# A change to a kernel

A Trainium2 kernel in raw Bass. Each change is traced through the code before it is run; then its result is given, and at the end why.

## The inputs

From the reference program:

~~~python
kernel_name = 'mk_gnn_preln_d2_gnn_r8_7c23f2'
~~~

The reference program's inputs, by name, type and shape:

~~~text
x: float32 [1250, 512]
src: int32 [20000]
dst: int32 [20000]
edge_attr_64: float32 [20000, 64]
L0_gnn_eps: float32 []
L0_gnn_W1: float32 [512, 1024]
L0_gnn_b1: float32 [1024]
L0_gnn_g1: float32 [1024]
L0_gnn_be1: float32 [1024]
L0_gnn_W2: float32 [1024, 512]
L0_gnn_b2: float32 [512]
L0_gnn_g2: float32 [512]
L0_gnn_be2: float32 [512]
L1_gnn_W1: float32 [1088, 512]
L1_gnn_b1: float32 [512]
L1_gnn_W2: float32 [512, 512]
L1_gnn_b2: float32 [512]
L1_gnn_W3: float32 [1024, 512]
L1_gnn_b3: float32 [512]
L1_gnn_W4: float32 [512, 512]
L1_gnn_b4: float32 [512]
L1_gnn_gamma: float32 [512]
L1_gnn_beta: float32 [512]
~~~

## The kernel

This version passes the check below. Parts that the changes do not touch are left out, as marked.

~~~python
from contextlib import ExitStack
import concourse.bass as bass
from concourse import mybir
ALU = mybir.AluOpType
ACT = mybir.ActivationFunctionType
F32 = mybir.dt.float32
F32R = mybir.dt.float32r
F16 = mybir.dt.float16
I16 = mybir.dt.int16
I32 = mybir.dt.int32
AX = mybir.AxisListType
P = 128
NODES, DIM, HID0, EDGE_DIM = 1250, 512, 1024, 64
EDGES = 20000
NT = -(-NODES // P)
NP = NT * P
KD = DIM // P
# ... lines 18 to 27 left out
KEYS = NT * DW
# ... lines 29 to 33 left out
PW = 2 * P
EDGE_PAIRS = -(-EDGES // PW)
LAST = (EDGE_PAIRS - 1) // 2
SLOTS = 4
BLOCKS = 4
BW = NP // BLOCKS
LN_EPS = BN_EPS = 1e-5
Z_MAX = 20.0
SQ_SCALE = 2.0 ** 33
SQ_BACK = 2.0 ** -66
BN_PIECES = [(b * BW, min((b + 1) * BW, NODES)) for b in range(BLOCKS)]
LN_GROUPS = [(a, min(a + 3, NT)) for a in range(0, NT, 3)]
LG = len(LN_GROUPS)
FILLS = [(a, min(a + 4, NT)) for a in range(0, NT, 4)]
# ... lines 48 to 54 stand in the diff
    with ctx:
        place = [nc.sbuf_base + (-nc.sbuf_base) % 64]
        def sb(name, shape, dt=F32, at=None):
            size = 2 if dt in (F16, I16) else 4
            for n in shape[1:]:
                size *= n
            if at is None:
                at = place[0]
                place[0] += size + (-size) % 32
            return nc.alloc_sbuf_tensor_at(name, shape, dt, offset=at), at + size + (-size) % 32
        X, _ = sb("x_nodes", [P, NT, DIM])
        h_at = place[0]
        H, agg_at = sb("h_nodes", [P, NT, DIM])
        AGG, _ = sb("agg_nodes", [P, NT, DIM])
        t1_at = place[0]
        T1, _ = sb("act_t", [P, KD, NP])
        h1t_at = place[0]
        H1T, _ = sb("hidden_t", [P, KH, NP])
        wa_at = place[0]
        WA, wb_at = sb("weights_a", [P, 2 * KD, DIM])
        WB, w2_at = sb("weights_b", [P, 2 * KD, DIM])
        WA0 = WA[:, :, :].rearrange("p (k h) n -> p k (h n)", k=KD)
        UPAIRS = KD // 2
        W2_HI, _ = sb("w2_hi", [P, KD, DIM], F32R)
        W2_LO, _ = sb("w2_lo", [P, KD, DIM], F32R)
        WE_HI, _ = sb("we_hi", [P, DIM], F32R)
        WE_LO, w2_end = sb("we_lo", [P, DIM], F32R)
        b2_at = place[0]
        B2_R, _ = sb("b2_parts", [P, DIM], F32R)
        ONES_R, _ = sb("ones", [P, P], F32R)
        rows_at = place[0]
        ROWS, _ = sb("rows", [P, 5, DIM])
        IDENT, _ = sb("ident", [P, P])
        SRC, _ = sb("src", [P, TILES], I32)
        DST, _ = sb("dst", [P, TILES], I32)
        REL_G, _ = sb("dst_in_group", [P, TILES])
        FROM_LOW, _ = sb("from_low", [P, GROUPS])
        BELOW_LOW, _ = sb("below_low", [P, GROUPS])
        RANGE, _ = sb("tile_range", [1, R_WORDS * GROUPS], I32)
        MIN_ROW, _ = sb("lowest_row", [1, HALVES * GROUPS], I32)
        ANY, _ = sb("any_more", [1, HALVES + 1], I32)
        ONEHOT, _ = sb("onehot", [P, 2, 2, P], F32R)
        XHOT_R, _ = sb("onehot_extra_r", [P, 2, P], F32R)
        COLS, _ = sb("cols", [P, NCOLS])
        STATS, _ = sb("stats", [P, NT, 12])
        BSTATS, _ = sb("bn_stats", [P, KH, 6 * BLOCKS])
        MV, _ = sb("bn_mean_var", [P, KH, 2])
        LN_MV, _ = sb("ln_mean_var", [P, NT, 2])
        NBIAS, _ = sb("ln_bias", [P, NT])
        RSTD, _ = sb("rstd", [P, NT])
        TMP, _ = sb("tmp", [P, 5, NT])
        SCALE, _ = sb("bn_scale", [P, KH])
        SHIFT, _ = sb("bn_shift", [P, KH])
        EPS1, _ = sb("eps1", [P, 1])
        CONST, _ = sb("consts", [P, 2])
        PLACE, _ = sb("partition", [P, 1])
        iota_at = place[0]
        IOTA, _ = sb("iota", [P, NP])
        W4, at = sb("w4", [P, KD, DIM], at=iota_at)
        XWORK_0, at = sb("mish3_work_0", [P, 2, BW], at=at)
        XWORK_1, _ = sb("mish3_work_1", [P, 2, BW], at=b2_at)
        XWORK = (XWORK_0[:, :, :], XWORK_1[:, :, :])
        assert max(place[0], at) <= nc.sbuf_usable_end
        DST_G, at = sb("dst_groups", [GROUPS, GROUP * P], I32, at=t1_at)
        RNG_G, at = sb("range_groups", [GROUPS, R_WORDS], I32, at=at)
        LOHI, at = sb("lowest_highest", [GROUPS, 2], I32, at=at)
        LOW2, at = sb("lowest_of_half", [GROUPS, HALVES], at=at)
        SPREAD, at = sb("lowest_on_diagonal", [GROUPS, GROUPS, HALVES], at=at)
        HIGH2, at = sb("highest_of_half", [GROUPS, HALVES], I32, at=at)
        MULTI, at = sb("past_window", [GROUPS, 1], I32, at=at)
        SPAN, at = sb("span", [GROUPS, HALVES], at=at)
        PASSED, at = sb("stretches_passed", [GROUPS, HALVES, MORE_MAX], at=at)
        NEG_DW, at = sb("minus_stretches", [P, MORE_MAX + 1], at=at)
        RANGES_I, at = sb("ranges_int", [P, GROUPS, R_WORDS], I32, at=at)
        RANGES, at = sb("ranges", [P, GROUPS, R_WORDS], at=at)
        WINDOW, at = sb("in_window", [P, GROUPS], at=at)
        DSTF, at = sb("dst_f", [P, TILES], at=at)
        NEXT_G, at = sb("in_next_g", [P, TILES], at=at)
        SRC_I, at = sb("src_parts_int", [P, 2, TILES], I32, at=at)
        SRC_F, at = sb("src_parts", [P, 2, TILES], at=at)
        KEY, at = sb("key", [P, TILES], at=at)
        NEG_KEY, at = sb("minus_key", [P, TILES], at=at)
        NEG_LO, at = sb("minus_src_low", [P, TILES], at=at)
        WIDE_KEY, at = sb("wide_key", [P, TILES], at=at)
        REL_MIN, at = sb("dst_from_lowest", [P, TILES], at=at)
        assert at <= h1t_at
        LO_F, HI_F = SRC_F[:, 0, :], SRC_F[:, 1, :]
        COUNTS, at = sb("edge_counts", [P, NT, AW], I16, at=h1t_at)
        A_LO, at = sb("counts_lo", [P, 2, NP], F32R, at=at)
        assert at <= h1t_at + 4 * KH * NP
        KHOT, at = sb("key_onehot", [P, SLOT, MADE, KEYS], F16, at=wa_at)
        SHOT, at = sb("src_onehot", [P, SLOT, MADE, P], F16, at=at)
        ABS_D, at = sb("distances", [P, 2, KEYS + P], F16, at=at)
        HOTS_A, at = sb("both_onehots", [P, SLOT, KEYS + P], F16, at=at)
        XKHOT, at = sb("key_onehot_extra", [P, 2, KEYS], F16, at=at)
        XSHOT, at = sb("src_onehot_extra", [P, 2, P], F16, at=at)
        IOTA_H, at = sb("iota_half", [P, KEYS], F16, at=at)
        IOTA_K, at = sb("iota_wide_key", [P, NT, DW], at=at)
        assert at <= w2_end
        A_HI, at = sb("counts_hi", [P, 2, NP], F32R, at=wb_at)
        DIAG, at = sb("counts_diagonal", [P, 2, P], at=at)
        assert at <= w2_at
        H0_HI, _ = sb("h0_hi", [P, NT, DIM], F32R, at=agg_at)
        H0_LO, _ = sb("h0_lo", [P, NT, DIM], F32R, at=h_at)
        W2_RAW, WE_RAW = AGG[:, 0:KD, :], AGG[:, KD, :]
        W01_LO, _ = sb("w01_lo", [P, KD, HID0], F32R, at=wa_at)
        W01_HI, at = sb("w01_hi", [P, KD, HID0], F32R, at=w2_at)
        assert at <= w2_end
        W02_LO, _ = sb("w02_lo", [P, KH, DIM], F32R, at=wb_at)
        W02_HI, at = sb("w02_hi", [P, KH, DIM], F32R, at=agg_at)
        assert at <= t1_at
        Z0_HI, _ = sb("z0_t_hi", [P, KD, NP], F32R, at=t1_at)
# ... lines 167 to 170 left out
        H1_LO, _ = sb("hidden_lo", [P, KH, NP], F32R, at=h1t_at)
# ... lines 172 to 175 left out
        HT_HI, _ = sb("h_t_hi", [P, KD, NP], F32R, at=t1_at)
        HT_LO, _ = sb("h_t_lo", [P, KD, NP], F32R, at=h1t_at + 4 * KD * NP)
        W1_LO, _ = sb("w1_lo", [P, 2 * KD, DIM], F32R, at=wa_at)
        W1_HI, _ = sb("w1_hi", [P, 2 * KD, DIM], F32R, at=wb_at)
        PST, _ = sb("p_stage", [P, NT, DIM], at=h1t_at)
        EA, at = sb("mish1_work", [P, KD, PW], at=t1_at)
        EB, at = sb("mish2_work", [P, 2, DIM], at=at)
        HF, at = sb("h_full", [P, KD, PW], at=at)
        MSG, at = sb("message", [P, 2, DIM], at=at)
        MSG_HI, at = sb("message_hi", [P, 2, DIM], F32R, at=at)
        assert at <= h1t_at
        GP, at = sb("gather_pq", [P, 2 * SLOTS, DIM], at=h1t_at)
        AT_RAW, at = sb("edge_attr", [P, 2, PW], at=at)
        AT_R, at = sb("edge_attr_parts", [P, 2, PW], F32R, at=at)
        assert at <= h1t_at + 4 * KD * NP
        H_HI, at = sb("h_hi", [P, 2, KD, PW], F32R, at=h1t_at + 4 * KD * NP)
# ... lines 192 to 205 stand in the diff
        Z1v = Z1[:, :, :].rearrange("p b (c e) -> p (b c) e", c=2)
        p_tab = nc.dram_tensor("p_table", [NP, DIM], F32)
        q_tab = nc.dram_tensor("q_table", [NP, DIM], F32)
        r_tab = nc.dram_tensor("range_table", [GROUPS, R_WORDS], I32)
        def sem(name):
# ... lines 211 to 217 stand in the diff
            ("range_out", "range_in", "ranges_in", "range_ready"))
        pool_const, dve_const, dve_chain = (sem(n) for n in ("pool_const", "dve_const", "dve_chain"))
        var_ready, std_ready, h_ready = (sem(n) for n in ("var_ready", "std_ready", "h_ready"))
        src_ready, key_ready, src_hot, key_hot, hot_act, distance_made = (sem(n) for n in
            ("src_ready", "key_ready", "src_hot", "key_hot", "hot_act", "distance_made"))
        counted, counts_added, x_added, h0_hi, h0_lo = (sem(n) for n in
            ("counted", "counts_added", "x_added", "h0_hi", "h0_lo"))
        diag_made, a_raw, a_hi, a_raw_lo, a_lo, z0_part = (sem(n) for n in
            ("diagonal_made", "a_raw_hi_made", "a_hi_made", "a_raw_lo_made", "a_lo_made", "z0_part"))
        norm_done, scale_ready, drow_in, r2_moved, rows_in = (sem(n) for n in
            ("norm_done", "scale_ready", "drow_in", "r2_moved", "rows_in"))
        gat1 = [sem(f"gathered1_{j}") for j in range(SLOTS)]
# ... lines 230 to 237 stand in the diff
            ("w01_hi_made", "w01_lo_made", "w02_hi_made", "w02_lo_made", "w1_hi_made", "w1_lo_made"))
        z0_hi, z0_lo, h1_hi, h1_lo, ht_hi, ht_lo = (sem(n) for n in
            ("z0_hi_made", "z0_lo_made", "h1_hi_made", "h1_lo_made", "ht_hi_made", "ht_lo_made"))
        q_moved, p_stored, q_stored = sem("q_moved"), sem("p_stored"), sem("q_stored")
        attr_in = [sem(f"attr_in{j}") for j in range(2)]
        attr_hi, attr_ready = sem("attr_hi"), sem("attr_ready")
# ... lines 244 to 249 left out
        u_bias, u_exp, u_cut, u_sq, u_ln, u_r, u_ready = (sem(n) for n in
# ... lines 251 to 254 left out
        def range_words(row, word, n):
            return RANGE[0:1, bass.ds(R_WORDS * row + word, n)]
        def live(s):
            return not isinstance(s, int) or 0 <= s < EDGE_PAIRS
        def after(s, first):
# ... lines 260 to 266 stand in the diff
        VAR_LN3 = VAR_LN2 + FN
        SUMS1 = 1
        EDGE_GROUPS = -(-EDGE_PAIRS // 2)
# ... lines 270 to 276 left out
        Z0_READY = (7, 7, 10, 12)
        MM_1 = 0
# ... lines 279 to 284 stand in the diff
            sp.dma_start(DST_G[:, :], dst_rows.rearrange("(g t) e -> g (t e)", t=GROUP)).then_inc(drow_in, 16)
            sp.dma_start(SRC[:, :], src_cols).then_inc(idx_in, 16)
            sp.dma_start(DST[:, :], dst_cols).then_inc(idx_in, 16)
            for g, (a, b) in enumerate(LN_GROUPS):
                sp.dma_start(X[:, a:b, :], x[a * P:b * P, :].rearrange("(t p) d -> p t d", p=P)).then_inc(x_in[g], 16)
            sp.dma_start(COLS[:, :], cols).then_inc(small_in, 16)
# ... lines 291 to 303 left out
            sp.dma_start(ROWS[:, :, :], rows.partition_broadcast(P)).then_inc(rows_in, 16)
            sp.dma_start(WA[:, :, :], w1[0:2 * DIM, :].rearrange("(k p) n -> p k n", p=P)).then_inc(w1_in, 16)
            sp.wait_ge(mm_done, MM_PQ)
            sp.dma_start(W2_RAW, w2.rearrange("(k p) n -> p k n", p=P)).then_inc(split_in, 16)
            for half in range(2):
                sp.dma_start(WE_RAW[EDGE_DIM * half:EDGE_DIM * (half + 1), :], w1[2 * DIM:, :]).then_inc(split_in, 16)
# ... lines 310 to 315 stand in the diff
            for nt in range(NT):
                sp.wait_ge(q_moved, nt + 1)
                sp.dma_start(q_tab[nt * P:(nt + 1) * P, :], AGG[:, nt, :]).then_inc(q_stored, 16)
            def attributes(i, pairs=2):
                for j in range(pairs):
# ... lines 321 to 331 stand in the diff
            sp.dma_start(W4[:, :, :], w4.rearrange("(k p) n -> p k n", p=P)).then_inc(w4_in, 16)
            for nt in range(NT):
                n = min(P, NODES - nt * P)
                sp.wait_ge(out_ready, nt + 1)
                sp.dma_start(out[nt * P:nt * P + n, :], H[0:n, nt, :]).then_inc(out_stored, 16)
            sp.wait_ge(out_stored, 16 * NT)
        @block.gpsimd
        def _(pool):
# ... lines 340 to 349 left out
            nc.gpsimd.affine_select(out=IDENT[:, :], in_=IDENT[:, :], compare_op=ALU.not_equal, fill=1.0,
                                    base=0, pattern=[[-1, P]], channel_multiplier=1).then_inc(pool_const, 1)
# ... lines 352 to 388 left out
            def gather_q(s):
                j = s % SLOTS
                pool.wait_ge(gat1[j], 64 * (s // SLOTS) + 32)
                for k in range(2):
                    nc.gpsimd.indirect_dma_start(
                        GP[:, 2 * j + k, :], None, q_tab[:, :],
                        bass.IndirectOffsetOnAxis(ap=DST[:, 2 * s + k:2 * s + k + 1], axis=0),
                        compute_op=ALU.add).then_inc(gat1[j], 16)
# ... lines 397 to 402 stand in the diff
            for s in range(SLOTS, EDGE_PAIRS):
# ... lines 404 to 415 stand in the diff
            pe.reg_mov(extras, 1)
            more = pe.alloc_register("pe_more")
            def load_extra(row):
                pe.load(more, range_words(row, R_EXTRA, 1))
                return pe.snap(more, min_val=0, max_val=NT - 1)
            def load_more(row, half):
                pe.load(more, range_words(row, R_MORE + half, 1))
                return pe.snap(more, min_val=0, max_val=MORE_MAX)
            def segment_sum(bank, hots, rows):
                for j, (hot, row) in enumerate(zip(hots, rows)):
                    mm = pe.matmul(bank, hot, row, start=(j == 0), stop=(j == len(hots) - 1))
# ... lines 427 to 495 left out
            def transpose_node(source, nt, moved):
                fill([source[:, nt, c * P:(c + 1) * P] for c in range(KD)], (moved, nt + 1))
# ... lines 498 to 537 left out
            def pq(part, nt, moved, base):
# ... lines 539 to 541 left out
                for k in range(KD):
                    for a, w in ((HT_LO, W1_HI), (HT_HI, W1_LO), (HT_HI, W1_HI)):
                        mm = pe.matmul(Z2[:, 2 * part + nt % 2, :], a[:, k, nt * P:(nt + 1) * P], w[:, KD * part + k, :],
# ... lines 545 to 549 left out
            for nt in range(NT):
                pq(0, nt, mm_moved, FREE + MM_PQ)
                if nt + 2 < NT:
                    ht(nt + 2)
# ... lines 554 to 561 stand in the diff
                    if after(s, 1):
                        pe.wait_ge(h_full[b], s)
# ... lines 564 to 569 left out
                    for c in (2 * b, 2 * b + 1):
                        for w in (WE_HI, WE_LO):
                            mm = pe.matmul(Z1v[:, c, :], w[:, c * P:(c + 1) * P], AT_R[:, j, :],
                                           skip_group_check=True, start=False, stop=(w is WE_LO and c == 2 * b + 1))
                mm.then_inc(z1_done, 1)
            def z2(s, j, k):
                at, e = Z2[:, 2 * j + k, :], slice(k * P, (k + 1) * P)
# ... lines 577 to 582 stand in the diff
                    pe.matmul(at, H_HI[:, j, c, e], W2_LO[:, c, :], start=False, stop=False)
                    pe.matmul(at, H_HI[:, j, c, e], W2_HI[:, c, :], start=False, stop=False)
                if k == 0:
                    pe.wait_ge(h_lo, s + 1)
                for c in range(KD):
                    mm = pe.matmul(at, H_LO[:, j, c, e], W2_HI[:, c, :], start=False, stop=(c == KD - 1))
# ... lines 589 to 591 left out
            def segment1(s, j, last):
                pe.wait_ge(msg_lo, s + 1)
                for n, row in enumerate(MSG_ROWS):
                    mm = pe.matmul(SEG[:, 0, :], ONEHOT[:, j, n // 2, :], row, start=(j == 0 and n == 0), stop=(last and n == 3))
# ... lines 596 to 614 left out
            with pe.Fori(1, EDGE_PAIRS // SLOTS) as i:
                for j in range(SLOTS):
                    edge_step(SLOTS * i + j, j, 64 * (i + 1), 2 * i + (j - 4) // 2)
            for s in range(EDGE_PAIRS - EDGE_PAIRS % SLOTS, EDGE_PAIRS + 4):
                edge_step(s, s % SLOTS, 64 * (s // SLOTS + 1), (s - 4) // 2)
# ... lines 620 to 644 stand in the diff
                    mm = pe.matmul(SEG[:, nt % 2, :], UT[:, k, nt * P:(nt + 1) * P], W4[:, k, :],
                                   start=(k == 0), stop=(k == KD - 1))
                mm.then_inc(y_done, 1)
        @block.scalar
        def _(act):
            def normalise(target, source, func, base, done):
                for g, (a, b) in enumerate(LN_GROUPS):
# ... lines 652 to 655 left out
                    for nt in range(a, b):
                        nc.scalar.activation(target[:, nt, :], source[:, nt, :], func, bias=NBIAS[:, nt:nt + 1],
                                             scale=RSTD[:, nt:nt + 1]).then_inc(done, 1)
            ln_groups = [0]
            def move_hi_node(target, nt, base, done, scale=1.0):
                act.wait_ge(tr_done, base + nt + 1)
                nc.scalar.mul(target[:, :, nt * P:(nt + 1) * P],
                              TR[:, (base + nt) % 4, :].rearrange("p (c e) -> p c e", c=KD), scale).then_inc(done, 1)
            def move_hi(target, base, done, scale=1.0):
                for nt in range(NT):
                    move_hi_node(target, nt, base, done, scale)
            def move_product(base, target, on, bias, var, apply_at):
                def std(o):
                    act.wait_ge(var_ready, var + o + 1)
                    nc.scalar.activation(TMP[:, 3, o:o + 1], MV[:, o, 1:2], ACT.Sqrt, bias=CONST[:, 1:2]).then_inc(std_ready, 1)
                def apply(o):
                    act.wait_ge(bn_ready, var - VAR_BN1 + o + 1)
                    nc.scalar.activation(target[:, o, :], target[:, o, :], ACT.Relu, bias=SHIFT[:, o:o + 1],
                                         scale=SCALE[:, o:o + 1]).then_inc(bn_applied, 1)
                for o in range(on):
                    for b in range(BLOCKS):
                        act.wait_ge(mm_done, base + BLOCKS * o + b + 1)
                        nc.scalar.activation(target[:, o, b * BW:(b + 1) * BW], Z2[:, b, 0:BW], ACT.Identity,
                                             bias=COLS[:, bias + o:bias + o + 1]).then_inc(mm_moved, 1)
# ... lines 680 to 784 left out
            def normalise_2(nt):
                if nt % 4 == 0:
                    act.wait_ge(scale_ready, LG + nt // 4 + 1)
                nc.scalar.activation(H[:, nt, :], X[:, nt, :], ACT.Relu, bias=NBIAS[:, nt:nt + 1],
                                     scale=RSTD[:, nt:nt + 1]).then_inc(h_ready, 1)
# ... lines 790 to 796 left out
            for nt in range(NT):
# ... lines 798 to 803 left out
                    w1_high(KD + nt)
                if nt > 0:
# ... lines 806 to 811 stand in the diff
                if after(s, 1):
                    act.wait_ge(h_full[1], s)
                nc.scalar.activation(EA[:, :, :], Z1v[:, :, :], ACT.Exp).then_inc(a_exp, 1)
            def sq1(s):
                act.wait_ge(a_exp, s + 1)
                nc.scalar.activation(EA[:, :, :], EA[:, :, :], ACT.Square, bias=SQ_SCALE, scale=SQ_SCALE).then_inc(a_sq, 1)
# ... lines 818 to 862 left out
            with act.Fori(1, LAST - 1) as i:
                for j in range(2):
                    edge_step(2 * i + j, j, 16 * (i + 2))
# ... lines 866 to 887 stand in the diff
            chain = [0]
            def link(ins):
                chain[0] += 1
                ins.then_inc(dve_chain, 1)
                dve.wait_ge(dve_chain, chain[0])
# ... lines 893 to 910 left out
            def batch_norm(source, on, gamma, beta, base, var, between=None):
                for o in range(on):
# ... lines 913 to 919 left out
                    dve.wait_ge(dve_chain, chain[0])
# ... lines 921 to 923 left out
                    link(nc.vector.reciprocal(TMP[:, 0, c], TMP[:, 3, c]))
                    link(nc.vector.tensor_tensor(SCALE[:, c], TMP[:, 0, c], COLS[:, gamma + o:gamma + o + 1], ALU.mult))
                    link(nc.vector.tensor_tensor(TMP[:, 1, c], MV[:, o, 0:1], SCALE[:, c], ALU.mult))
                    nc.vector.tensor_tensor(SHIFT[:, c], COLS[:, beta + o:beta + o + 1], TMP[:, 1, c], ALU.subtract).then_inc(bn_ready, 1)
            def move_lo(target, high, base, high_made, done, scale=1.0):
                for nt in range(NT):
                    dve.wait_ge(high_made, nt + 1)
                    at = slice(nt * P, (nt + 1) * P)
                    nc.vector.scalar_tensor_tensor(target[:, :, at], TR[:, (base + nt) % 4, :].rearrange("p (c e) -> p c e", c=KD),
                                                   scale, high[:, :, at].bitcast(F32), ALU.mult, ALU.subtract).then_inc(done, 1)
            range_regs = [[dve.alloc_register(f"dve_range{n}_{j}") for j in range(2 * HALVES)] for n in range(SLOT)]
            def load_range(n, row):
                dve.load(range_regs[n][:R_USED], range_words(row, R_LOW, R_USED))
            def load_stretch(n, row):
                dve.load(range_regs[n][:HALVES], MIN_ROW[0:1, HALVES * row:HALVES * (row + 1)])
            def low_tile(n):
                return dve.snap(range_regs[n][R_LOW], min_val=0, max_val=NT - 1)
            def make_hots(hots, rel, tile, past=0):
                for j, at in enumerate(hots):
# ... lines 943 to 946 left out
            def add_sums(n, row, bank):
                next_tile = dve.snap(range_regs[n][R_NEXT], min_val=0, max_val=NT - 1)
                for nt, where in ((low_tile(n), FROM_LOW), (next_tile, BELOW_LOW)):
                    at = node_tile(nt)
                    ins = nc.vector.scalar_tensor_tensor(at, bank, where[:, bass.ds(row, 1)], at, ALU.mult, ALU.add)
                return ins
            def sums_extra(n, rel, tile, hots, bank, added):
                past = dve.snap(range_regs[n][R_EXTRA], min_val=0, max_val=NT - 1)
                with dve.If(past > 0):
                    low = low_tile(n)
                    with dve.Fori(0, past) as k:
# ... lines 958 to 965 left out
                        nc.vector.tensor_tensor(node_tile(nt), node_tile(nt), bank, ALU.add).then_inc(xagg_done, 1)
# ... lines 967 to 970 left out
                dve.wait_ge(xagg_done, extra)
# ... lines 972 to 978 stand in the diff
            link(nc.vector.memset(RNG_G[:, :], 0))
            dve.wait_ge(drow_in, 16)
            def for_tables(step):
                for ins in step(RNG_G, LOHI, MULTI):
                    ins.then_inc(dve_chain, 1)
                    chain[0] += 1
# ... lines 985 to 1191 left out
            for q, (a, b) in enumerate(FILLS):
# ... lines 1193 to 1196 left out
                for nt in range(a, b):
                    nc.vector.bn_stats(STATS[:, nt, 6:12], X[:, nt, FIRST:]).then_inc(dve_chain, 1)
                chain[0] += b - a
                for nt in range(a, b):
                    dve.wait_ge(dve_chain, chain[0] - (b - 1 - nt))
                    ins = nc.vector.bn_aggr(LN_MV[:, nt, :], STATS[:, nt, :])
                    if nt == b - 1:
                        ins.then_inc(var_ready, 1)
            ln_scale(FN - 1, VAR_LN2, FILLS)
            move_lo(HT_LO, HT_HI, TR_HT, ht_hi, ht_lo)
            dve.wait_ge(split_in, 48)
            dve.wait_ge(rows_in, 16)
            link(nc.vector.tensor_scalar(W2_RAW, W2_RAW, -2.0, None, ALU.mult))
            nc.vector.tensor_copy(W2_HI[:, :, :], W2_RAW).then_inc(dve_chain, 1)
            nc.vector.tensor_copy(WE_HI[:, :], WE_RAW).then_inc(dve_chain, 1)
            nc.vector.tensor_copy(B2_R[0:1, :], ROWS[0:1, ROW_B2, :]).then_inc(dve_chain, 1)
            nc.vector.tensor_copy(B2_R[32:33, :], ROWS[32:33, ROW_B2, :]).then_inc(dve_chain, 1)
            chain[0] += 4
            dve.wait_ge(dve_chain, chain[0])
            nc.vector.tensor_tensor(W2_LO[:, :, :], W2_RAW, W2_HI[:, :, :].bitcast(F32), ALU.subtract).then_inc(dve_chain, 1)
            nc.vector.tensor_tensor(WE_LO[:, :], WE_RAW, WE_HI[:, :].bitcast(F32), ALU.subtract).then_inc(dve_chain, 1)
# ... lines 1218 to 1230 stand in the diff
                nc.vector.tensor_tensor(low, AT_RAW[EDGE_DIM:P, j, :], low.bitcast(F32), ALU.subtract).then_inc(attr_ready, 1)
            def full1(s, h):
# ... lines 1233 to 1301 left out
            with dve.Fori(2, LAST - 1) as i:
                for j in range(2):
                    edge_step(2 * i + j, j, i)
            for s in range(2 * (LAST - 1), EDGE_PAIRS + 3):
# ... lines 1306 to 1322 stand in the diff
                    dve.wait_ge(norm_done, nt + 1)
                    link(nc.vector.tensor_tensor(H[:, nt, :], H[:, nt, :], ROWS[:, ROW_GAMMA, :], ALU.mult))
                    nc.vector.tensor_tensor(H[:, nt, :], H[:, nt, :], X[:, nt, :], ALU.add).then_inc(out_ready, 1)
            for g, (a, b) in enumerate(LN_GROUPS):
# ... lines 1327 to 1336 left out
def kernel(**inputs):
# ... lines 1338 to 1345 left out
    dst = np.full(TILES * P, NP - 1, np.int32)
    dst[:EDGES] = get("dst")
    attr = np.zeros((TILES * P, EDGE_DIM), np.float32)
# ... lines 1349 to 1355 stand in the diff
        "dst_cols": dst.reshape(TILES, P).T,
# ... lines 1357 to 1374 left out
~~~

## The check

Each version is built for the chip and then run in the instruction-level simulator with its race detector on. The run must end, and the outputs must be finite and agree with the reference within bounds. A version can fail by a data race, a semaphore race, a deadlock, NaN or inf, wrong values, a read of memory that it has not written, or a refusal by the build. The simulator fills memory that was never written with NaN and refuses most reads of bytes that still belong to an earlier tile.

## Change 1, to the kernel above

~~~diff
--- before.py
+++ after.py
@@ -48,7 +48,7 @@
 FN = len(FILLS)
 CB1, CG1, CBE1, CB2, CG2, CBE2, CB3 = 0, 8, 16, 24, 28, 32, 36
 NCOLS = 40
-ROW_B1, ROW_B2, ROW_B4, ROW_GAMMA, ROW_BETA = range(5)
+ROW_B1, ROW_B2, ROW_BETA, ROW_B4, ROW_GAMMA = range(5)
 def gnn_kernel(nc, x, src_cols, dst_cols, dst_rows, edge_attr_t, eps, cols, rows, w01, w02,
                w1, w2, w3, w4, out):
     ctx = ExitStack()
@@ -192,14 +192,21 @@
         H_LO, at = sb("h_lo", [P, 2, KD, PW], F32R, at=at)
         MSG_LO, at = sb("message_lo", [P, 2, DIM], F32R, at=at)
         assert at <= h1t_at + 4 * KH * NP
-        HN_HI, _ = sb("hn_t_hi", [P, KD, NP], F32R, at=t1_at)
-        HN_LO, _ = sb("hn_t_lo", [P, KD, NP], F32R, at=h1t_at)
         AG_HI, _ = sb("agg_t_hi", [P, KD, NP], F32R, at=h1t_at + 4 * KD * NP)
         AG_LO, at = sb("agg_t_lo", [P, KD, NP], F32R, at=w2_at)
         assert at <= w2_end
-        W3_HI, _ = sb("w3_hi", [P, 2 * KD, DIM], F32R, at=wa_at)
-        W3_LO, _ = sb("w3_lo", [P, 2 * KD, DIM], F32R, at=wb_at)
-        UT, _ = sb("u_t", [P, KD, NP], at=agg_at)
+        W3_HI, _ = sb("w3_hi", [P, 2, KD, DIM], F32R, at=wa_at)
+        W3_LO, _ = sb("w3_lo", [P, 2, KD, DIM], F32R, at=wb_at)
+        W3A_LO, W3A_HI = W3_HI[:, 0, :, :], W3_LO[:, 0, :, :]
+        W3B_HI, W3B_LO = W3_HI[:, 0, :, :], W3_LO[:, 0, :, :]
+        UP_0, _ = sb("u_part_0", [P, 6, BW], at=wa_at + 4 * KD * DIM)
+        UP_1, _ = sb("u_part_1", [P, 6, BW], at=wb_at + 4 * KD * DIM)
+        UP_2, _ = sb("u_part_2", [P, 4, BW], at=rows_at)
+        assert 4 * 6 * BW <= 4 * KD * DIM and 4 * 4 * BW <= 4 * 3 * DIM
+        UT, _ = sb("u_t", [P, KD, NP], at=t1_at)
+        def u_part(o, b):
+            n = BLOCKS * o + b
+            return (UP_0, UP_1, UP_2)[n // 6][:, n % 6, :]
         BANKS = ctx.enter_context(nc.psum_tensor("banks", [P, 8, 512], F32))
         Z1, SEG, Z2 = BANKS[:, 0:2, :], BANKS[:, 2:4, :], BANKS[:, 4:8, :]
         TR = BANKS[:, 0:4, :]
@@ -211,7 +218,8 @@
             return ctx.enter_context(nc.semaphore(name))
         idx_in, small_in, w01_in, w02_in = (sem(n) for n in ("idx_in", "small_in", "w01_in", "w02_in"))
         x_in = [sem(f"x_in{g}") for g in range(LG)]
-        split_in, w1_in, w3_in, w4_in = (sem(n) for n in ("split_in", "w1_in", "w3_in", "w4_in"))
+        split_in, w1_in, w3a_in, w3_in, w4_in = (sem(n) for n in ("split_in", "w1_in", "w3a_in", "w3_in", "w4_in"))
+        w3a_hi, w3a_lo, up_moved, rows_used = (sem(n) for n in ("w3a_hi_made", "w3a_lo_made", "up_moved", "rows_used"))
         low_spread, low_sent, any_made, counts_zero, counts_done = (sem(n) for n in
             ("low_spread", "low_sent", "any_made", "counts_zero", "counts_done"))
         range_out, range_in, ranges_in, range_ready = (sem(n) for n in
@@ -230,8 +238,8 @@
         hot_ready, seg_done, agg_done = sem("hot_ready"), sem("seg_done"), sem("agg_done")
         xhot_ready, xseg_done, xagg_done = sem("xhot_ready"), sem("xseg_done"), sem("xagg_done")
         tr_done = sem("tr_done")
-        w3_hi, w3_lo, ag_hi, ag_lo, hn_hi, hn_lo = (sem(n) for n in
-            ("w3_hi_made", "w3_lo_made", "ag_hi_made", "ag_lo_made", "hn_hi_made", "hn_lo_made"))
+        w3_hi, w3_lo, ag_hi, ag_lo = (sem(n) for n in
+            ("w3_hi_made", "w3_lo_made", "ag_hi_made", "ag_lo_made"))
         mm_done, mm_moved = sem("mm_done"), sem("mm_moved")
         bn_ready, bn_applied = sem("bn_ready"), sem("bn_applied")
         w01_hi, w01_lo, w02_hi, w02_lo, w1_hi, w1_lo = (sem(n) for n in
@@ -260,7 +268,6 @@
             return not isinstance(s, int) or s >= first
         TR_HT = FN * KD
         TR_AG = TR_HT + NT
-        TR_HN = TR_AG + NT
         VAR_BN1 = LG
         VAR_BN2 = VAR_BN1 + KH
         VAR_LN2 = VAR_BN2 + KD
@@ -279,6 +286,8 @@
         FREE = 4
         MM_2 = BLOCKS * KH
         MM_PQ = MM_2 + BLOCKS * KD
+        MM_UP = MM_PQ + 2 * NT
+        MM_U = MM_UP + BLOCKS * KD
         TABLE_STORED = 16 * NT
         @block.sync
         def _(sp):
@@ -310,6 +319,7 @@
             for nt in range(NT):
                 sp.wait_ge(mm_moved, FREE + MM_PQ + nt + 1)
                 sp.dma_start(p_tab[nt * P:(nt + 1) * P, :], PST[:, nt, :]).then_inc(p_stored, 16)
+            sp.dma_start(WA[:, 0:KD, :], w3[0:DIM, :].rearrange("(k p) n -> p k n", p=P)).then_inc(w3a_in, 16)
             sp.wait_ge(p_stored, TABLE_STORED)
             for j in range(2):
                 sp.dma_start(AT_RAW[:, j, :], edge_attr_t[j, :, :]).then_inc(attr_in[j], 16)
@@ -321,11 +331,13 @@
                     sp.wait_ge(attr_ready, 2 * i + j - 1)
                     sp.dma_start(AT_RAW[:, j, :], edge_attr_t[bass.ds(2 * i + j, 1), :, :]
                                  .rearrange("o p e -> (o p) e")).then_inc(attr_in[j], 16)
-            with sp.Fori(1, 1 + 2 * KD) as i:
+            attributes(1)
+            sp.wait_ge(mm_done, MM_U)
+            with sp.Fori(2, 2 + KD) as i:
                 attributes(i)
-                sp.dma_start(WB[:, bass.ds(i - 1, 1), :].rearrange("p o n -> p (o n)"),
-                             w3[bass.ds((i - 1) * P, P), :]).then_inc(w3_in, 16)
-            with sp.Fori(1 + 2 * KD, EDGE_PAIRS // 2) as i:
+                sp.dma_start(WB[:, bass.ds(i - 2, 1), :].rearrange("p o n -> p (o n)"),
+                             w3[bass.ds(DIM + (i - 2) * P, P), :]).then_inc(w3_in, 16)
+            with sp.Fori(2 + KD, EDGE_PAIRS // 2) as i:
                 attributes(i)
             attributes(EDGE_PAIRS // 2, EDGE_PAIRS % 2)
             sp.wait_ge(tr_done, TR_AG + 1)
@@ -397,6 +409,10 @@
             pool.wait_ge(p_stored, TABLE_STORED)
             for s in range(SLOTS):
                 gather_p(s)
+            pool.wait_ge(w3a_in, 16)
+            nc.gpsimd.tensor_copy(W3A_HI, WA[:, 0:KD, :]).then_inc(w3a_hi, 1)
+            pool.wait_ge(w3a_hi, 1)
+            nc.gpsimd.tensor_tensor(W3A_LO, WA[:, 0:KD, :], W3A_HI.bitcast(F32), ALU.subtract).then_inc(w3a_lo, 1)
             pool.wait_ge(q_stored, TABLE_STORED)
             for s in range(SLOTS - 1):
                 gather_q(s)
@@ -404,12 +420,12 @@
                 gather_p(s)
                 gather_q(s - 1)
             gather_q(EDGE_PAIRS - 1)
-            for n in range(KD):
+            for n in range(KD // 2):
                 c = slice(2 * n, 2 * n + 2)
-                pool.wait_ge(w3_in, 16 * 2 * KD)
-                nc.gpsimd.tensor_copy(W3_HI[:, c, :], WB[:, c, :]).then_inc(w3_hi, 1)
+                pool.wait_ge(w3_in, 16 * KD)
+                nc.gpsimd.tensor_copy(W3B_HI[:, c, :], WB[:, c, :]).then_inc(w3_hi, 1)
                 pool.wait_ge(w3_hi, n + 1)
-                nc.gpsimd.tensor_tensor(W3_LO[:, c, :], WB[:, c, :], W3_HI[:, c, :].bitcast(F32), ALU.subtract).then_inc(w3_lo, 1)
+                nc.gpsimd.tensor_tensor(W3B_LO[:, c, :], WB[:, c, :], W3B_HI[:, c, :].bitcast(F32), ALU.subtract).then_inc(w3_lo, 1)
         @block.tensor
         def _(pe):
             extras = pe.alloc_register("pe_extras")
@@ -554,8 +570,23 @@
             pe.wait_ge(w1_lo, 2 * KD)
             for nt in range(NT):
                 pq(1, nt, q_moved, 0)
+            def u_terms(bank, high_w, low_w, high, low, o, b):
+                nodes = slice(b * BW, (b + 1) * BW)
+                for k in range(KD):
+                    for n, (w, a) in enumerate(((high_w, low), (low_w, high), (high_w, high))):
+                        mm = pe.matmul(bank, w[:, k, o * P:(o + 1) * P], a[:, k, nodes],
+                                       start=(k == 0 and n == 0), stop=(k == KD - 1 and n == 2))
+                mm.then_inc(mm_done, 1)
+            pe.wait_ge(w3a_lo, 1)
             pe.wait_ge(mm_moved, FREE + MM_PQ + NT)
-            pe.wait_ge(q_moved, NT)
+            for o in range(KD):
+                for b in range(BLOCKS):
+                    n = BLOCKS * o + b
+                    if n == 2:
+                        pe.wait_ge(q_moved, NT)
+                    if n >= 4:
+                        pe.wait_ge(up_moved, n - 3)
+                    u_terms(Z2[:, n % 4, 0:BW], W3A_HI, W3A_LO, HT_HI, HT_LO, o, b)
             def z1(s, slot, j, gathered):
                 pe.wait_ge(gat1[slot], gathered)
                 for b in range(2):
@@ -577,6 +608,8 @@
                 if k == 0:
                     if after(s, 2):
                         pe.wait_ge(msg_full, s - 1)
+                    else:
+                        pe.wait_ge(up_moved, BLOCKS * KD)
                     pe.wait_ge(h_hi, s + 1)
                 pe.matmul(at, ONES_R[:, :], B2_R[:, :], start=True, stop=False)
                 for c in range(KD):
@@ -620,25 +653,21 @@
             extra_sums = pe.snap(extras)
             pe.wait_ge(xagg_done, extra_sums)
             pe.wait_ge(agg_done, SUMS1 + EDGE_GROUPS)
-            for nt in range(NT):
-                transpose_node(AGG, nt, ag_lo)
-            for nt in range(NT):
-                transpose_node(H, nt, hn_lo)
-            pe.wait_ge(w3_lo, KD)
-            pe.wait_ge(ag_lo, NT)
-            pe.wait_ge(hn_lo, NT)
-            with pe.Fori(0, BLOCKS) as b:
+            pe.wait_ge(w3_lo, KD // 2)
+            turned = 0
+            for b in range(BLOCKS):
+                needed = -(-(b + 1) * BW // P)
+                for nt in range(turned, min(needed + 2, NT)):
+                    transpose_node(AGG, nt, ag_lo)
+                turned = min(needed + 2, NT)
+                pe.wait_ge(ag_lo, needed)
                 for o in range(KD):
-                    pe.wait_ge(u_ready, UPAIRS * b + o // 2 + 1)
-                    for k in range(2 * KD):
-                        high, low = (HN_HI, HN_LO) if k < KD else (AG_HI, AG_LO)
-                        for n, (w, a) in enumerate(((W3_HI, low), (W3_LO, high), (W3_HI, high))):
-                            mm = pe.matmul(Z2[:, o, 0:BW], w[:, k, o * P:(o + 1) * P], a[:, k % KD, bass.ds(b * BW, BW)],
-                                           start=(k == 0 and n == 0), stop=(k == 2 * KD - 1 and n == 2))
-                    mm.then_inc(mm_done, 1)
+                    if b > 0:
+                        pe.wait_ge(u_bias, KD * (b - 1) + o + 1)
+                    u_terms(Z2[:, o, 0:BW], W3B_HI, W3B_LO, AG_HI, AG_LO, o, b)
             pe.wait_ge(w4_in, 16)
             for nt in range(NT):
-                pe.wait_ge(u_ready, UPAIRS + UPAIRS * (((nt + 1) * P - 1) // BW + 1))
+                pe.wait_ge(u_ready, UPAIRS * (((nt + 1) * P - 1) // BW + 1))
                 if nt >= 2:
                     pe.wait_ge(y_moved, nt - 1)
                 for k in range(KD):
@@ -806,6 +835,13 @@
                     p_out(nt - 1)
             p_out(NT - 1)
             ln_groups[0] += FN
+            for o in range(KD):
+                for b in range(BLOCKS):
+                    n = BLOCKS * o + b
+                    act.wait_ge(mm_done, MM_UP + n + 1)
+                    if n == 12:
+                        act.wait_ge(rows_used, 2 * NT)
+                    nc.scalar.activation(u_part(o, b), Z2[:, n % 4, 0:BW], ACT.Identity, bias=COLS[:, CB3 + o:CB3 + o + 1]).then_inc(up_moved, 1)
             nc.scalar.preload_act_table_set("natural_log_exp_and_others")
             def exp1(s):
                 act.wait_ge(z1_done, s + 1)
@@ -866,22 +902,16 @@
             for s in range(2 * (LAST - 1), EDGE_PAIRS + 2):
                 edge_step(s, s % 2, 16 * (s // 2 + 2))
             move_hi(AG_HI, TR_AG, ag_hi, scale=-2.0)
-            move_hi(HN_HI, TR_HN, hn_hi)
-            with act.Fori(0, BLOCKS) as b:
-                for q in range(UPAIRS):
-                    n, work = UPAIRS * b + q, XWORK[q]
-                    for o in (2 * q, 2 * q + 1):
-                        act.wait_ge(mm_done, MM_PQ + 2 * NT + KD * b + o + 1)
-                        nc.scalar.activation(UT[:, o, bass.ds(b * BW, BW)], Z2[:, o, 0:BW], ACT.Identity,
-                                             bias=COLS[:, CB3 + o:CB3 + o + 1]).then_inc(u_bias, 1)
-                    act.wait_ge(u_cut, n + 1)
-                    nc.scalar.activation(work, work, ACT.Exp).then_inc(u_exp, 1)
-                    act.wait_ge(u_exp, n + 1)
-                    nc.scalar.activation(work, work, ACT.Square, bias=1.0).then_inc(u_sq, 1)
-                    act.wait_ge(u_sq, n + 1)
-                    nc.scalar.activation(work, work, ACT.Ln, bias=1.0).then_inc(u_ln, 1)
-                    act.wait_ge(u_ln, n + 1)
-                    nc.scalar.activation(work, work, ACT.Exp, scale=-1.0).then_inc(u_r, 1)
+            for n in range(UPAIRS * BLOCKS):
+                work = XWORK[n % UPAIRS]
+                act.wait_ge(u_cut, n + 1)
+                nc.scalar.activation(work, work, ACT.Exp).then_inc(u_exp, 1)
+                act.wait_ge(u_exp, n + 1)
+                nc.scalar.activation(work, work, ACT.Square, bias=1.0).then_inc(u_sq, 1)
+                act.wait_ge(u_sq, n + 1)
+                nc.scalar.activation(work, work, ACT.Ln, bias=1.0).then_inc(u_ln, 1)
+                act.wait_ge(u_ln, n + 1)
+                nc.scalar.activation(work, work, ACT.Exp, scale=-1.0).then_inc(u_r, 1)
             normalise(H, H, ACT.Identity, VAR_LN3, norm_done)
         @block.vector
         def _(dve):
@@ -972,7 +1002,7 @@
             nc.vector.memset(B2_R[:, :].bitcast(F32), 0.0).then_inc(dve_chain, 1)
             nc.vector.memset(ONES_R[:, :].bitcast(F32), 1.0).then_inc(dve_chain, 1)
             chain[0] += 2
-            for n, (start, count) in enumerate(((mm_moved, FREE), (u_ready, UPAIRS),
+            for n, (start, count) in enumerate(((mm_moved, FREE),
                                                 (xhot_ready, 1), (xseg_done, 1), (xagg_done, 1))):
                 nc.vector.memset(TMP[:, 0, n:n + 1], 0.0).then_inc(start, count)
             nc.vector.memset(CONST[:, 1:2], LN_EPS).then_inc(dve_const, 1)
@@ -1218,13 +1248,12 @@
             nc.vector.tensor_tensor(B2_R[32:33, :], ROWS[32:33, ROW_B2, :], B2_R[32:33, :].bitcast(F32), ALU.subtract).then_inc(dve_chain, 1)
             chain[0] += 3
             dve.wait_ge(dve_chain, chain[0])
-            def wide(row):
-                return ROWS[:, row:row + 1, :].broadcast_to([P, NT, DIM])
             dve.wait_ge(h_ready, 2 * NT)
-            link(nc.vector.tensor_tensor(X[:, :, :], X[:, :, :], wide(ROW_BETA), ALU.add))
             for nt in range(NT):
                 dve.wait_ge(mm_done, MM_PQ + NT + nt + 1)
                 nc.vector.tensor_tensor(AGG[:, nt, :], Z2[:, 2 + nt % 2, :], ROWS[:, ROW_B1, :], ALU.add).then_inc(q_moved, 1)
+                nc.vector.tensor_tensor(X[:, nt, :], X[:, nt, :], ROWS[:, ROW_BETA, :], ALU.add).then_inc(rows_used, 1)
+                nc.vector.tensor_tensor(H[:, nt, :], H[:, nt, :], ROWS[:, ROW_B4, :], ALU.add).then_inc(rows_used, 1)
             def attr_rest(s, j):
                 dve.wait_ge(attr_hi, s + 1)
                 low = AT_R[EDGE_DIM:P, j, :]
@@ -1306,17 +1335,25 @@
                 edge_step(s, s % 2, s // 2)
             dve.wait_ge(agg_done, SUMS1 + EDGE_GROUPS)
             move_lo(AG_LO, AG_HI, TR_AG, ag_hi, ag_lo, scale=-2.0)
-            move_lo(HN_LO, HN_HI, TR_HN, hn_hi, hn_lo)
-            link(nc.vector.tensor_tensor(H[:, :, :], H[:, :, :], wide(ROW_B4), ALU.add))
-            with dve.Fori(0, BLOCKS) as b:
-                for q in range(UPAIRS):
-                    n, work = UPAIRS * b + q, XWORK[q]
-                    at = UT[:, 2 * q:2 * q + 2, bass.ds(b * BW, BW)]
-                    dve.wait_ge(u_bias, 2 * n + 2)
-                    dve.wait_ge(u_ready, UPAIRS + n - 1)
-                    nc.vector.tensor_scalar(work, at, Z_MAX, None, ALU.min).then_inc(u_cut, 1)
-                    dve.wait_ge(u_r, n + 1)
-                    nc.vector.scalar_tensor_tensor(at, work, -0.5, at, ALU.add, ALU.mult).then_inc(u_ready, 1)
+            def u_start(n):
+                b, q = n // UPAIRS, n % UPAIRS
+                for o in (2 * q, 2 * q + 1):
+                    dve.wait_ge(mm_done, MM_U + KD * b + o + 1)
+                    nc.vector.tensor_tensor(UT[:, o, b * BW:(b + 1) * BW], Z2[:, o, 0:BW], u_part(o, b), ALU.add).then_inc(u_bias, 1)
+                dve.wait_ge(u_bias, 2 * n + 2)
+                if n >= UPAIRS:
+                    dve.wait_ge(u_ready, n - UPAIRS + 1)
+                nc.vector.tensor_scalar(XWORK[q], UT[:, 2 * q:2 * q + 2, b * BW:(b + 1) * BW], Z_MAX, None, ALU.min).then_inc(u_cut, 1)
+            def u_end(n):
+                b, q = n // UPAIRS, n % UPAIRS
+                at = UT[:, 2 * q:2 * q + 2, b * BW:(b + 1) * BW]
+                dve.wait_ge(u_r, n + 1)
+                nc.vector.scalar_tensor_tensor(at, XWORK[q], -0.5, at, ALU.add, ALU.mult).then_inc(u_ready, 1)
+            u_start(0)
+            for n in range(UPAIRS * BLOCKS):
+                if n + 1 < UPAIRS * BLOCKS:
+                    u_start(n + 1)
+                u_end(n)
             def finish(g):
                 a, b = LN_GROUPS[g]
                 for nt in range(a, b):
@@ -1349,7 +1386,7 @@
     attr[:EDGES] = get("edge_attr_64")
     attr = attr.reshape(PAIRS, PW, EDGE_DIM).transpose(0, 2, 1)
     columns = ["L0_gnn_b1", "L0_gnn_g1", "L0_gnn_be1", "L0_gnn_b2", "L0_gnn_g2", "L0_gnn_be2", "L1_gnn_b3"]
-    rows = ["L1_gnn_b1", "L1_gnn_b2", "L1_gnn_b4", "L1_gnn_gamma", "L1_gnn_beta"]
+    rows = ["L1_gnn_b1", "L1_gnn_b2", "L1_gnn_beta", "L1_gnn_b4", "L1_gnn_gamma"]
     arrays = {
         "x": x,
         "src_cols": src.reshape(TILES, P).T,
~~~

### Trace

1. Hunks in order.
- Row order: ROWS indices become B1=0, B2=1, BETA=2, B4=3, GAMMA=4.
- Buffers: HN_HI/HN_LO go. W3_HI/W3_LO become [P,2,KD,DIM] with W3A/W3B views. UP_0..2 are added, and UT moves from agg_at to t1_at.
- Semaphores: w3a_in, w3a_hi, w3a_lo, up_moved and rows_used are added; hn_* go. TR_HN goes, and MM_UP and MM_U are added.
- sync: first half of w3 into WA[:,0:KD]; attributes(1); wait mm_done MM_U; second half of w3 into WB[:,0:KD].
- gpsimd: splits W3A early and W3B late.
- tensor: u_terms over HT before the edges, an up_moved wait in z2, and a tail that interleaves AG transposes with u_terms.
- scalar: writes u_part, and its tail loses the UT move. vector: X and H adds go per node, and the tail gets u_start/u_end. The u_ready seed goes.
- host: row names are reordered.

2. Constants. NT = 10, NP = 1280, BW = 320, KD = 4, KH = 8. MM_2 = 32, MM_PQ = 48, MM_UP = 68, MM_U = 84, FN = 3, TR_AG = 12 + 10 = 22. Host rows (b1, b2, beta, b4, gamma) match the new indices.

3. Does the WA load overwrite W1_LO in use? The load follows `sp.wait_ge(mm_moved, FREE + MM_PQ + nt + 1)` for nt = 9, so every pq(0,..) is finished. pq(1,..) reads rows KD + k, the second half (offset 8192 on). The first half is free. W3A_HI lies at wb_at's first half, equally free once pq(0) ends, and gpsimd writes it after w3a_in.

4. W3A_LO shares bytes with WA[:,0:KD], same shape and order. `pool.wait_ge(w3a_hi, 1)` stands between the copy and the in-place subtract. All operands are SBUF, so they are legal for GpSimd. `pe.wait_ge(w3a_lo, 1)` covers both results.

5. UP buffers. UP_0 and UP_1 take 6*320*4 = 7680 of 8192 bytes in the second halves. The first write follows mm_done 69, after all of pq(1). UP_2 takes 5120 of 6144 bytes, rows B1, B2 and BETA. Are those rows still read? At n = 12 scalar waits rows_used 20, the last X and H adds. The B1 reads are covered by PE's `pe.wait_ge(q_moved, NT)` at n = 2. The B2 reads lie before the vector's chained wait. B4 and GAMMA are at rows 3 and 4, untouched.

6. Banks in the early u_terms. n = 0,1 use Z2 banks 0,1, free after mm_moved; n = 2,3 use banks 2,3 after q_moved 10. n = 4 waits up_moved 1, n = 15 waits 12. z2(0) and z2(1) wait up_moved 16 before writing. No overlap with the scalar reads remains.

7. H now gains B4 early. Does any PE transpose read it afterwards? Vector waits mm_done MM_PQ + NT + nt + 1, and the ht transposes were issued within the pq(0) loop. PE matmuls start and complete in program order, as the Trainium skill states in its TensorE page. The old HN transposes are gone, so no later matmul input needs the H without B4.

8. HT_HI (t1_at) and HT_LO (h1t_at + 20480) are read until mm_done 84. EA is first written by exp1, after scalar's 16 u_part moves. GP and AT_* stay in the lower 20480 bytes of h1t. This holds.

9. Sync against a stall: attributes(1) waits attr_ready 1 and 2, produced in the edge prologue; the lines making attr_hi are left out. `sp.wait_ge(mm_done, MM_U)` needs 84, the 16 early u_terms, which wait only on w3a_in's chain, mm_moved, q_moved and up_moved. None needs a later sync instruction. The WB loads then overwrite W3A_HI after its last reader. w3_in reaches 4*16 = 64, and w3_lo reaches 2, matching `pe.wait_ge(w3_lo, KD // 2)`.

10. PE tail. `needed = -(-(b + 1) * BW // P)` gives floor(-320/128) = -3, so 3; then 5, 8, 10.
- b = 0: transposes nodes 0..4, waits ag_lo 3, and the four u_terms bring mm_done to 88.
- b = 1: transposes nodes 5,6 (turned = 7), waits ag_lo 5, then `pe.wait_ge(u_bias, KD * (b - 1) + o + 1)` = u_bias 1 at o = 0.
- b = 2: would transpose nodes 7,8,9.

11. Who raises u_bias? Scalar's increments on UT were removed. The only printed source left is `u_start`: `...u_part(o, b), ALU.add).then_inc(u_bias, 1)` on vector. The seeding loop lists mm_moved, xhot_ready, xseg_done and xagg_done, with no u_bias.

12. Can vector reach u_start(0) while PE is at b = 1? Before it stands `move_lo(AG_LO, AG_HI, TR_AG, ag_hi, ag_lo, scale=-2.0)`, whose loop runs all nt in range(10) with `dve.wait_ge(high_made, nt + 1)`. For nt = 7 it waits ag_hi 8. Scalar's move_hi for nt = 7 waits `tr_done, base + nt + 1` = 22 + 8 = 30. PE has filled only nodes 0..6, so tr_done stands at 29.

13. The cycle: PE waits u_bias 1; vector waits ag_hi 8; scalar waits tr_done 30; PE would issue that transpose only in b = 2. Each queue executes its waits in order, so none can move. Might an ag_lo wait inside fill alter this? The body of fill is left out, but it could only add waits; it cannot produce node 7 early.

14. Remaining places. UT at t1_at is written after mm_done 85, when EA, HF and MSG have been consumed, and AGG stays intact for the transposes. XWORK_1 is 2560 bytes, exactly B2_R plus ONES_R. u_end(n) raises u_ready from zero, and the y loop asks for UPAIRS times the block count, at most 8, consistent without the seed.

15. Weighing. Memory placement and the early phase close. The riskiest accesses, the in-place W3A split and UP_2 over ROWS, are covered by waits. The tail's three-engine cycle does not depend on timing: it occurs on every schedule once the edge loop ends, before any output is stored. The forecast is a deadlock, with PE stuck at block 1.

Verdict before the run: it deadlocks (chance of passing: 3 in 100).

### Result

The version deadlocked.

~~~text
DeadlockException: Deadlock detected!
simulate(): machine quiescent with 64 timeline(s) still parked — deadlock:
  core 0 I-316: parked on SemWait { wait: SyncWait { sync_type: semaphore, id: 218, ant_name: Some("out_ready"), wait_mode: sem_ge_imm, wait_value: Some(1), wait_reg: None }, receive_overhead_ns: 0 }
  core 0 I-5772: parked on SemWait { wait: SyncWait { sync_type: semaphore, id: 209, ant_name: Some("u_bias"), wait_mode: sem_ge_imm, wait_value: Some(1), wait_reg: None }, receive_overhead_ns: 29 }
~~~

## Trying a fix

Steps 11 to 13 found it: I-5772 parked on `u_bias` value 1 is PE at b = 1, o = 0, and `out_ready` 1 is sync waiting downstream. The repair tried here is to issue transposes 7 to 9 before PE's first `u_bias` wait.

~~~diff
--- before.py
+++ after.py
@@ -658,7 +658,8 @@
             for b in range(BLOCKS):
                 needed = -(-(b + 1) * BW // P)
-                for nt in range(turned, min(needed + 2, NT)):
+                upto = NT if b > 0 else needed + 2
+                for nt in range(turned, upto):
                     transpose_node(AGG, nt, ag_lo)
-                turned = min(needed + 2, NT)
+                turned = upto
                 pe.wait_ge(ag_lo, needed)
                 for o in range(KD):
~~~

PE now issues nodes 0 to 4 at b = 0 and 5 to 9 at b = 1, so `tr_done` reaches 32, `move_lo` ends, and `u_start(0)` raises `u_bias` from `mm_done` 85 and 86. Bank reuse inside the left-out `fill` likely needs `ag_lo` at most 6, which vector gives freely. The early product and the overlap at block 0 stay. The remaining risk is a race or wrong value in the tail that the deadlock hid; the printed waits appear to cover it. Chance of passing: 86 in 100.

The patched version passed the check.

The run confirms that issuing all ten AGG transposes before the first `u_bias` wait ends the stall; the patched version was not run on a chip. It cures the fault and adds no wait. Nodes 7 to 9 are no longer held back to block 2, so that part of the interleaving is given up. That `fill` "likely needs `ag_lo` at most 6" was a guess at left-out lines, and the run shows only that its waits are met.

## Why change 1 failed

The deciding rule comes from the code: each queue executes its waits in order, and waits that form a cycle across queues never end. Before the change PE turned all ten AGG nodes before its first product wait, and the first `u_ready` waits were met by a seed of `UPAIRS`. A chip would hang too, since the Trainium skill's page on debugging hangs lists an unsatisfiable set of waits as a cause.

The trace in hindsight. Steps 10 to 13 decided it, and both the result and the patched version's pass bear them out.

Step 7 claims more than the printed lines show in "the ht transposes were issued within the pq(0) loop". The printed `if nt + 2 < NT:` issues `ht(2)` to `ht(9)`, eight of ten; the place of the other two is in left-out lines.

Step 9 rested on the left-out edge prologue for `attr_hi`, and step 13 on the left-out body of `fill`. The failing run settles both as far as stalls go: the tensor queue got past the edge loop and the block 1 transposes to the `u_bias` wait. The pass of the patched version also bears out the placement of memory in steps 3 to 6, 8 and 14, as far as this check reaches.

To carry over. When a batch of transposes is split so that later ones follow a new wait on another engine, check that the increment for that wait does not stand, on its own queue, behind a loop that consumes the whole batch. Compare the items issued before the wait with the items that loop demands.
